# A change to a kernel

A Trainium2 kernel in raw Bass. Each change is traced through the code before it is run; then its result is given, and at the end why.

## The inputs

From the reference program:

~~~python
kernel_name = 'mk_decoder_preln_d1_seqx_r8_17dff2'
~~~

The reference program's inputs, by name, type and shape:

~~~text
x: float32 [8, 128, 512]
ctx_4096: float32 [8, 128, 512]
L0_attn_Wq: float32 [512, 4096]
L0_attn_Wk: float32 [512, 1024]
L0_attn_Wv: float32 [512, 1024]
L0_attn_Wo: float32 [4096, 512]
L0_xattn_Wq: float32 [128, 128]
L0_xattn_bq: float32 [128]
L0_xattn_Wk: float32 [128, 128]
L0_xattn_bk: float32 [128]
L0_xattn_Wv: float32 [128, 128]
L0_xattn_bv: float32 [128]
L0_xattn_proj_k: float32 [512, 32]
L0_xattn_proj_v: float32 [512, 32]
L0_xattn_Wm: float32 [128, 128]
L0_xattn_bm: float32 [128]
L0_ffn_A_w: float32 [512, 512]
L0_ffn_B_w: float32 [512, 512]
L0_ffn_Wq_w: float32 [16, 512]
L0_ffn_keys: float32 [64, 16]
~~~

## The kernel

This version passes the check below. Parts that the changes do not touch are left out, as marked.

~~~python
import concourse.bass as bass
import numpy as np
from concourse import mybir
from contextlib import ExitStack
F32 = mybir.dt.float32
F32R = mybir.dt.float32r
BF16 = mybir.dt.bfloat16
ALU = mybir.AluOpType
ACT = mybir.ActivationFunctionType
AX = mybir.AxisListType
P = 128
B = 8
HID = 512
C = HID // P
KVH = 8
GRP = 4
H = KVH * GRP
D = 128
WIN = 64
BLK = 32
NB = P // BLK
SPAN = WIN + BLK
LW = [BLK * (i + 1) for i in range(NB)]
LO = [sum(LW[:i]) for i in range(NB)]
LT = sum(LW)
HALF = B // 2
N = KVH * B
NQ = N // HALF
VR = 3
THETA = 10000.0
GATE_NORM = 16.0
EPS = 1e-5
BIG = 1e30
XH, XK = 16, 32
XD = P // XH
XJ = XH * XK // P
NT = HID // P
E_NUM, RANK, TOP_K, RDIM = 64, 8, 16, 16
SCALING = 2.0
K_ID, K_COS, K_SIN, K_MS, K_ML = 0, P, 2 * P, 3 * P, 3 * P + NB * SPAN
K_AB = K_ML + HID
K_ALL = K_AB + P + LT
# ... lines 43 to 69 left out
XG = XH // XJ
R_HM, R_GM = 0, XH
R_WQ = R_GM + XG
R_WK, R_WV, R_WM, R_B = R_WQ + P, R_WQ + 2 * P, R_WQ + 3 * P, R_WQ + 4 * P
R_ALL = R_B + 4
BY_HEAD = np.arange(P).reshape(XD, XH).T.reshape(P)
def head_masks():
    head = np.arange(P)[:, None] // XD
    return np.concatenate([head == np.arange(XH)[None, :], head % XG == np.arange(XG)[None, :]], 1).astype(np.float32)
# ... lines 79 to 93 left out
UNITS = weight_units()
SLOTS = 4
NUMBER = {u[:3]: i for i, u in enumerate(UNITS)}
LOADS = [2 if u[0] == "kv" else 1 for u in UNITS]
def landed(u):
    return 16 * sum(LOADS[v] for v in range(u % SLOTS, u + 1, SLOTS))
def units_at(n):
    return [i for i, u in enumerate(UNITS) if u[3] == n]
BASE = 16512
KB = 1024
# ... lines 104 to 106 left out
def program(nc, ctx, x, consts, small, ctxT, proj, keysT, Wr, Wq, Wk, Wv, Wo, AT, BT, out):
    sem = lambda n: ctx.enter_context(nc.semaphore(n))
    at = lambda n, s, o, d=F32: nc.alloc_sbuf_tensor_at(n, s, d, offset=BASE + o)
    taken = [0]
    def sb(name, shape, dtype=F32):
        size = int(np.prod(shape[1:])) * (2 if dtype == BF16 else 4)
        place = taken[0]
        taken[0] += -(-size // 32) * 32
        assert BASE + taken[0] <= 229344, (name, taken[0])
        return at(name, shape, place, dtype)
# ... lines 117 to 131 left out
    xs = sb("xs", [P, B, HID])
# ... lines 133 to 158 left out
    router = sb("router", [P, C, E_NUM])
# ... lines 160 to 182 left out
    mv3 = sb("mv3", [P, 2])
    ve3 = sb("ve3", [P, 1])
    ln3 = sb("ln3", [P, 1])
    y3 = sb("y3", [P, 1])
    nta3 = sb("nta3", [P, 1])
    ntb3 = sb("ntb3", [P, 1])
    rs3 = sb("rs3", [P, 1])
    xmx = sb("xmx", [P, 2, XH])
    xsm = sb("xsm", [P, 2, XH])
    xrz = sb("xrz", [P, 2, XH])
    top = sb("top", [P, 8])
# ... lines 194 to 196 left out
    grz = sb("grz", [P, 1])
# ... lines 198 to 201 left out
    gt = sb("gt", [P, E_NUM])
    hms = sb("hms", [P, XH])
    kvb = sb("kvb", [P, 2, XK])
    WQ, WOH = 32 * KB, 64 * KB
    FIN = 148 * KB
# ... lines 207 to 220 left out
    h3 = at("h3", [P, HID], WOH + 6 * KB)
    vbT = at("vbT", [P, 2, P], WOH + 8 * KB)
    h3T = at("h3T", [P, C, P], WOH + 12 * KB)
    zg = at("zg", [P, HID], WOH + 14 * KB)
    zs = at("zs", [P, HID], WOH + 16 * KB)
    fs = at("fs", [P, HID], WOH + 18 * KB)
    h3T_hi, h3T_lo, zgT_hi, zgT_lo = (at(n, [P, C, P], 96 * KB + 2 * KB * i, F32R)
                                      for i, n in enumerate(("h3T_hi", "h3T_lo", "zgT_hi", "zgT_lo")))
    fin = at("fin", [P, 2, HID], FIN)
    ident = cst[:, K_ID:K_ID + P]
    mask_w = cst[:, K_MS:K_MS + NB * SPAN]
    mask_l = cst[:, K_ML:K_ML + HID]
    wqT, wkT, wvT, wmT = (cs[:, o:o + P] for o in (R_WQ, R_WK, R_WV, R_WM))
# ... lines 234 to 236 left out
    bank = [ctx.enter_context(nc.psum_tensor(f"bank{i}", [P, HID], F32)) for i in range(8)]
    Qp, TQ, TE, Sp, Lp, PO, Wp, Kp = bank
    h_banks = [Sp, Lp, TQ, TE]
    b_query, b_mix, b_route, b_z = Qp, PO, Kp, Wp
    b_scores, b_turned, b_f = (TQ, TE), Sp, Lp
    x_in = [sem(f"x_in{b}") for b in range(B)]
    ident_in = sem("ident_in")
    consts_in = sem("consts_in")
# ... lines 245 to 343 left out
    xsub_ok = sem("xsub_ok")
# ... lines 345 to 354 left out
    moments3 = sem("moments3")
    ve3_ok = sem("ve3_ok")
    ln3_ok = sem("ln3_ok")
    y3_ok = sem("y3_ok")
    newton3 = sem("newton3")
    h3_ok = sem("h3_ok")
    h3T_ps = sem("h3T_ps")
    h3T_ok = sem("h3T_ok")
    h3T_lo_ok = sem("h3T_lo_ok")
    router_ok = sem("router_ok")
    rs_ps = sem("rs_ps")
    sc_ok = sem("sc_ok")
# ... lines 367 to 369 left out
    gate_steps = sem("gate_steps")
    z_ps = sem("z_ps")
    zs_ok = sem("zs_ok")
    fs_ok = sem("fs_ok")
    zg_ok = sem("zg_ok")
    zT_ps = sem("zT_ps")
    zT_ok = sem("zT_ok")
    zT_lo_ok = sem("zT_lo_ok")
    f_ps = sem("f_ps")
    fin_ok = sem("fin_ok")
    stored = [sem("stored0"), sem("stored1")]
    def spread(ap, n):
        return ap.unsqueeze(2).broadcast_to([ap.shape[0], ap.shape[1], n])
    def table(lo, n):
        return cst[:, lo:lo + D].unsqueeze(1).broadcast_to([P, n, D])
    def banded(to=SPAN):
        return pw[:, 0:NB * (P + BLK)].rearrange("p (i s) -> p i s", i=NB)[:, :, 0:to]
    def steps(n, lag):
        return 0 <= n - lag < N
# ... lines 389 to 393 left out
    def _(sp):
        def load(u):
            kind, k, c, _ = UNITS[u]
            if u >= SLOTS:
                sp.wait_ge(w_ok, u - SLOTS + 1)
            to = raw[:, u % SLOTS, :]
            if kind == "kv":
                to = to.rearrange("p (c d) -> p c d", c=2)
                for a, of in enumerate((Wk, Wv)):
                    rows = of[2 * c * P:(2 * c + 2) * P, k * D:(k + 1) * D]
                    sp.dma_start(to[:, :, a * D:(a + 1) * D], rows.rearrange("(c p) n -> p c n", p=P)).then_inc(raw_in[u % SLOTS], 16)
            elif kind == "o":
                sp.dma_start(to, Wo[(GRP * k + c) * P:(GRP * k + c + 1) * P, :]).then_inc(raw_in[u % SLOTS], 16)
            elif k < KVH:
                sp.dma_start(to, Wq[c * P:(c + 1) * P, k * GRP * D:(k + 1) * GRP * D]).then_inc(raw_in[u % SLOTS], 16)
            else:
                sp.dma_start(to, (AT, BT)[k - KVH][c * P:(c + 1) * P, :]).then_inc(raw_in[u % SLOTS], 16)
        for b in range(B):
            sp.dma_start(xs[:, b, :], x[b]).then_inc(x_in[b], 16)
            if b == 1:
                sp.dma_start(ident, consts[:, K_ID:K_ID + P]).then_inc(ident_in, 16)
            if b == HALF - 1:
                load(0)
                load(1)
        load(2)
        load(3)
        sp.dma_start(cst[:, K_COS:K_AB], consts[:, K_COS:K_AB]).then_inc(consts_in, 16)
        sp.dma_start(dec[:, B - 1, :], consts[:, K_AB:K_ALL]).then_inc(sums_in, 16)
        load(4)
        load(5)
        sp.dma_start(proj_sb[:, :, :], proj.rearrange("(c p) k -> p c k", p=P)).then_inc(ctx_in, 16)
        for c in range(NT):
            sp.dma_start(ctx_sb[:, c, :, :], ctxT[:, c * P:(c + 1) * P, :].rearrange("b p d -> p b d")).then_inc(ctx_in, 16)
        sp.dma_start(cs[:, :], small).then_inc(small_in, 16)
        sp.dma_start(wr[:, :], Wr).then_inc(router_in, 16)
        sp.dma_start(keys[:, :], keysT).then_inc(router_in, 16)
        for u in range(6, len(UNITS)):
            load(u)
        for b in range(B):
            sp.wait_ge(fin_ok, b + 1)
            sp.dma_start(out[b], fin[:, b % 2, :]).then_inc(stored[b % 2], 16)
        for done in stored:
            sp.wait_ge(done, 16 * B // 2)
    @block.tensor
    def _(pe):
        def of_token(b):
            return [[t[:, c, b * P:(b + 1) * P] for c in range(C)] for t in (hT_hi, hT_lo)]
# ... lines 441 to 580 left out
        def query(b):
            pe.wait_ge(h2_ok, b + 1)
            if b >= 2:
                pe.wait_ge(vbT_ok, b - 1)
            elif b == 1:
                pe.wait_ge(qx_ok, 1)
            else:
                pe.wait_ge(q_ok, N)
            pe.matmul(b_query[:, :], wqT, h2[:, b % 2, :], start=True, stop=True).then_inc(qx_ps, 1)
        def xscores(b, i):
            t = NT * b + i
            pe.wait_ge(qx_ok, b + 1)
            pe.wait_ge(kbd_ok, b + 1)
            if t == 0:
                pe.wait_ge(qrT_ok, N)
            if t == 1:
                pe.wait_ge(qdT_ok, N)
            if t >= 2:
                pe.wait_ge(xsub_ok, t - 1)
            pe.matmul(b_scores[t % 2][:, :], qx[:, b % 2, i * P:(i + 1) * P],
                      kbd[:, b % 2, :, :].rearrange("p h k -> p (h k)"), start=True, stop=True).then_inc(xs_ps, 1)
# ... lines 602 to 669 left out
        def xtranspose(t):
            pe.wait_ge(xn_ok, t + 1)
            if t:
                pe.wait_ge(xt_ok, t)
            else:
                pe.wait_ge(ssub_ok, N)
            for j in range(XJ):
                mm = pe.transpose(b_turned[:, j * P:(j + 1) * P],
                                  ex[:, t % 3, :, :].rearrange("p h k -> p (h k)")[:, j * P:(j + 1) * P], ident)
            mm.then_inc(xt_ps, 1)
        def vtranspose(b):
            pe.wait_ge(vbd_ok, b + 1)
            pe.wait_ge(qx_ok, min(b + 2, B))
            pe.transpose(b_query[:, 0:P], vbd[:, :, :].rearrange("p h k -> p (h k)"), ident).then_inc(vbT_ps, 1)
        def xmix(b):
            pe.wait_ge(xt_ok, NT * b + NT)
            pe.wait_ge(vbT_ok, b + 1)
            if b:
                pe.wait_ge(x2_ok, b)
            else:
                pe.wait_ge(ob_ok, N)
            for j in range(XJ):
                own = slice(j * P // XJ, (j + 1) * P // XJ)
                mm = pe.matmul(b_mix[own, :], vbT[:, b % 2, own], pxT[:, b % 2, j, :], start=True, stop=True)
            mm.then_inc(xv_ps, 1)
        def xout(b):
            pe.wait_ge(xo_ok, b + 1)
            pe.matmul(b_mix[:, :], wmT, xo[:, :], start=True, stop=True).then_inc(wm_ps, 1)
        def tokens(b):
            pe.wait_ge(h3_ok, b + 1)
            if b:
                pe.wait_ge(sc_ok, b)
            else:
                pe.wait_ge(dec_ok, N)
            for c in range(C):
                mm = pe.transpose(b_route[:, c * P:(c + 1) * P], h3[:, c * P:(c + 1) * P], ident)
            mm.then_inc(h3T_ps, 1)
        def router_scores(b):
            pe.wait_ge(h3T_ok, b + 1)
            for c in range(C):
                mm = pe.matmul(b_route[:, 0:E_NUM], h3T[:, c, :], router[:, c, :], start=(c == 0), stop=(c == C - 1))
            mm.then_inc(rs_ps, 1)
        def high_part(to, hi, a):
            for c in range(C):
                pe.matmul(to[:, :], hi[:, c, :], wq_hi[a][:, c, :], start=(c == 0), stop=False)
        def low_parts(to, hi, lo, a):
            for c in range(C):
                pe.matmul(to[:, :], hi[:, c, :], wq_lo[a][:, c, :], start=False, stop=False)
            for c in range(C):
                mm = pe.matmul(to[:, :], lo[:, c, :], wq_hi[a][:, c, :], start=False, stop=(c == C - 1))
            return mm
        def begin_down(b):
            if b:
                pe.wait_ge(zT_lo_ok, b)
            else:
                pe.wait_ge(w_ok, NUMBER["q", KVH, C - 1] + 1)
                pe.wait_ge(x1_ok, N)
            pe.wait_ge(h3T_ok, b + 1)
            high_part(b_z, h3T_hi, 0)
        def end_down(b):
            pe.wait_ge(h3T_lo_ok, b + 1)
            low_parts(b_z, h3T_hi, h3T_lo, 0).then_inc(z_ps, 1)
        def turn(b):
            pe.wait_ge(zg_ok, b + 1)
            for c in range(C):
                mm = pe.transpose(b_z[:, c * P:(c + 1) * P], zg[:, c * P:(c + 1) * P], ident)
            mm.then_inc(zT_ps, 1)
        def begin_up(b):
            if b:
                pe.wait_ge(fs_ok, b)
            else:
                pe.wait_ge(lin_ok, N)
                pe.wait_ge(bt_ok, C)
            pe.wait_ge(zT_ok, b + 1)
            high_part(b_f, zgT_hi, 1)
        def end_up(b):
            pe.wait_ge(zT_lo_ok, b + 1)
            low_parts(b_f, zgT_hi, zgT_lo, 1).then_inc(f_ps, 1)
        for s in range(B + 3):
            fa, fb = s - 2, s - 3
            attends, mixes, routes, leaves = s < B, 1 <= s <= B, 0 <= fa < B, 0 <= fb
            if 1 <= s < B:
                xscores(s, 0)
            if mixes:
                xtranspose(NT * s - 2)
            if leaves:
                end_down(fb)
            if 1 <= s < B - 1:
                query(s + 1)
            if 1 <= s < B:
                xscores(s, 1)
            if mixes:
                xtranspose(NT * s - 1)
            if routes:
                tokens(fa)
            if leaves:
                turn(fb)
            if attends:
                vtranspose(s)
            if mixes:
                xmix(s - 1)
            if attends:
                xscores(s, 2)
                xtranspose(NT * s)
            if routes:
                router_scores(fa)
            if mixes:
                xout(s - 1)
            if leaves:
                begin_up(fb)
            if attends:
                xscores(s, 3)
                xtranspose(NT * s + 1)
            if leaves:
                end_up(fb)
            if routes:
                begin_down(fa)
    @block.scalar
    def _(act):
        act.preload_act_table_set("natural_log_exp_and_others")
        def rsqrt(g):
            of = slice(g * HALF, (g + 1) * HALF)
            act.wait_ge(var_ok, g + 1)
            act.activation(lnv[:, of], veps[:, of], ACT.Ln).then_inc(lnv_ok, 1)
            act.wait_ge(lnv_ok, g + 1)
            act.activation(rstd[:, of], lnv[:, of], ACT.Exp, scale=-0.5).then_inc(std_ok, 1)
        def hi_h(b):
            act.wait_ge(hT_ps, b + 1)
            act.activation(hT_hi[:, :, b * P:(b + 1) * P], h_banks[b % 4][:, :].rearrange("p (c t) -> p c t", c=C),
                           ACT.Copy).then_inc(hT_ok, 1)
        def hi(u):
            kind, k, c, _ = UNITS[u]
            act.wait_ge(raw_in[u % SLOTS], landed(u))
            source = raw[:, u % SLOTS, :]
            if kind == "kv":
                if k >= 1:
                    act.wait_ge(kv_ps, 4 * k)
                act.activation(wkv_hi[:, 2 * c:2 * c + 2, :], source.rearrange("p (c d) -> p c d", c=2), ACT.Copy).then_inc(hi_ok, 1)
            elif kind == "o":
                if k >= 2:
                    act.wait_ge(w_ps, B * (k - 1))
                if k == 1:
                    act.wait_ge(hT_ps, B)
                    act.wait_ge(router_ok, 1)
                act.activation(wo_hi[k % 2][:, c, :], source, ACT.Copy).then_inc(hi_ok, 1)
            else:
                if k >= 2:
                    act.wait_ge(q_ps, B * (k - 1))
                if k == 1:
                    act.wait_ge(cp_ps, 1)
                act.activation(wq_hi[k % 2][:, c, :], source, ACT.Copy).then_inc(hi_ok, 1)
# ... lines 821 to 903 left out
        def rsqrt2(g):
            of = slice(g * HALF, (g + 1) * HALF)
            act.wait_ge(ve2_ok, g + 1)
            act.activation(ln2[:, of], ve2[:, of], ACT.Ln).then_inc(ln2_ok, 1)
            act.wait_ge(ln2_ok, g + 1)
            act.activation(y2[:, of], ln2[:, of], ACT.Exp, scale=-0.5).then_inc(y2_ok, 1)
        def copy_query(b):
            act.wait_ge(qx_ps, b + 1)
            if b >= 2:
                act.wait_ge(xs_ps, NT * (b - 1))
            act.activation(qx[:, b % 2, :], b_query[:, :], ACT.Identity, bias=bq).then_inc(qx_ok, 1)
        def xexp(t):
            act.wait_ge(xsub_ok, t + 1)
            act.activation(ex[:, t % 3, :, :], ex[:, t % 3, :, :], ACT.Exp).then_inc(xexp_ok, 1)
# ... lines 918 to 1008 left out
            if n == N + 2:
                xexp(1)
        rsqrt2(1)
        def rsqrt3(b):
            act.wait_ge(ve3_ok, b + 1)
            act.activation(ln3[:, :], ve3[:, :], ACT.Ln).then_inc(ln3_ok, 1)
            act.wait_ge(ln3_ok, b + 1)
            act.activation(y3[:, :], ln3[:, :], ACT.Exp, scale=-0.5).then_inc(y3_ok, 1)
        def copy_xt(b, i):
            t = NT * b + i
            act.wait_ge(xt_ps, t + 1)
            if b >= 2:
                act.wait_ge(xv_ps, b - 1)
            act.activation(pxT[:, b % 2, :, i * P:(i + 1) * P], b_turned[:, :].rearrange("p (j n) -> p j n", j=XJ),
                           ACT.Copy).then_inc(xt_ok, 1)
        def copy_vT(b):
            act.wait_ge(vbT_ps, b + 1)
            if b >= 2:
                act.wait_ge(xv_ps, b - 1)
            act.activation(vbT[:, b % 2, :], b_query[:, 0:P], ACT.Copy).then_inc(vbT_ok, 1)
        def copy_mix(b):
            act.wait_ge(xv_ps, b + 1)
            if b:
                act.wait_ge(wm_ps, b)
            act.activation(xo[:, :], b_mix[:, :], ACT.Copy).then_inc(xo_ok, 1)
        def copy_h3T(b):
            act.wait_ge(h3T_ps, b + 1)
            if b:
                act.wait_ge(z_ps, b)
                act.wait_ge(h3T_lo_ok, b)
            turned = b_route[:, :].rearrange("p (c t) -> p c t", c=C)
            act.activation(h3T_hi[:, :, :], turned, ACT.Copy)
            act.activation(h3T[:, :, :], turned, ACT.Copy).then_inc(h3T_ok, 1)
        def copy_router_scores(b):
            act.wait_ge(rs_ps, b + 1)
            if b:
                act.wait_ge(marks, 4 * b - 2)
            act.activation(sc[:, :], b_route[:, 0:E_NUM], ACT.Copy).then_inc(sc_ok, 1)
        def exp_router(b):
            act.wait_ge(nt_ok, b + 1)
            if b:
                act.wait_ge(gate_steps, 3 * b - 2)
            act.activation(esc[:, :], sc[:, :], ACT.Exp, bias=ntop[:, 0:1]).then_inc(es_ok, 1)
        def copy_zT(b):
            act.wait_ge(zT_ps, b + 1)
            if b:
                act.wait_ge(f_ps, b)
            act.activation(zgT_hi[:, :, :], b_z[:, :].rearrange("p (c t) -> p c t", c=C), ACT.Copy).then_inc(zT_ok, 1)
        def copy_z(b):
            act.wait_ge(z_ps, b + 1)
            if b:
                act.wait_ge(zg_ok, b)
            act.wait_ge(gate_steps, 3 * b + 3)
            act.activation(zs[:, :], b_z[:, :], ACT.Copy, scale=grz[:, 0:1]).then_inc(zs_ok, 1)
        def copy_f(b):
            act.wait_ge(f_ps, b + 1)
            if b:
                act.wait_ge(fin_ok, b)
            act.activation(fs[:, :], b_f[:, :], ACT.Copy, scale=SCALING).then_inc(fs_ok, 1)
        for s in range(B + 4):
            fa, fb, fc = s - 2, s - 3, s - 4
            attends, mixes, routes, leaves = s < B, 1 <= s <= B, 0 <= fa < B, 0 <= fb < B
            if mixes:
                copy_xt(s - 1, 2)
            if fc >= 0:
                copy_f(fc)
            if routes:
                rsqrt3(fa)
            if 1 <= s < B:
                xexp(NT * s)
            if leaves:
                copy_z(fb)
            if 1 <= s < B - 1:
                copy_query(s + 1)
            if mixes:
                copy_xt(s - 1, 3)
            if routes:
                copy_h3T(fa)
            if leaves:
                copy_zT(fb)
            if 1 <= s < B:
                xexp(NT * s + 1)
            if attends:
                copy_vT(s)
            if mixes:
                copy_mix(s - 1)
            if attends:
                copy_xt(s, 0)
            if routes:
                copy_router_scores(fa)
            if attends:
                xexp(NT * s + 2)
            if attends:
                copy_xt(s, 1)
            if routes:
                exp_router(fa)
            if attends:
                xexp(NT * s + 3)
            if s == 0:
                for u in units_at(N):
                    hi(u)
    @block.vector
    def _(dve):
        def variances(g):
            for b in range(g * HALF, (g + 1) * HALF):
                dve.wait_ge(x_in[b], 16)
                dve.bn_stats(stats[:, b, :], xs[:, b, :]).then_inc(stats_ok, 1)
                dve.wait_ge(stats_ok, b + 1)
                dve.bn_aggr(mv[:, b, :], stats[:, b, :]).then_inc(mv_ok, 1)
            of = slice(g * HALF, (g + 1) * HALF)
            dve.wait_ge(mv_ok, HALF * g + HALF)
            dve.tensor_scalar(veps[:, of], mv[:, of, 1], EPS, None, ALU.add).then_inc(var_ok, 1)
        def normalise(g):
            of = slice(g * HALF, (g + 1) * HALF)
# ... lines 1123 to 1126 left out
            dve.wait_ge(newton_ok, 4 * g + 2)
            dve.tensor_scalar(newt[:, of], newt[:, of], -0.5, 1.5, ALU.mult, ALU.add).then_inc(newton_ok, 1)
            dve.wait_ge(newton_ok, 4 * g + 3)
            dve.tensor_tensor(rstd[:, of], rstd[:, of], newt[:, of], ALU.mult).then_inc(newton_ok, 1)
# ... lines 1131 to 1243 left out
        def newton(g):
            of = slice(g * HALF, (g + 1) * HALF)
            dve.wait_ge(y2_ok, g + 1)
            dve.tensor_tensor(nt2[:, of], y2[:, of], y2[:, of], ALU.mult).then_inc(newton2, 1)
            dve.wait_ge(newton2, 3 * g + 1)
            dve.tensor_tensor(nt2[:, of], nt2[:, of], ve2[:, of], ALU.mult).then_inc(newton2, 1)
            dve.wait_ge(newton2, 3 * g + 2)
            dve.tensor_scalar(nt2[:, of], nt2[:, of], -0.5, 1.5, ALU.mult, ALU.add).then_inc(newton2, 1)
            dve.wait_ge(newton2, 3 * g + 3)
            dve.tensor_tensor(rs2[:, of], y2[:, of], nt2[:, of], ALU.mult).then_inc(rs2_ok, 1)
        def normalise2(b):
            dve.wait_ge(rs2_ok, b // HALF + 1)
            if b == 0:
                dve.wait_ge(q_ps, N)
            if b >= 2:
                dve.wait_ge(qx_ps, b - 1)
            dve.tensor_scalar(h2[:, b % 2, :], xs[:, b, :], mv2[:, b, 0:1], rs2[:, b:b + 1], ALU.subtract,
                              ALU.mult).then_inc(h2_ok, 1)
# ... lines 1262 to 1267 left out
        def context_keys():
            dve.wait_ge(kvb_ok, 2)
            dve.wait_ge(kvx_ps, 1)
            for a in range(2):
                dve.tensor_tensor(kvx[:, a, :, :], Wp[:, a * B * XK:(a + 1) * B * XK].rearrange("p (b k) -> p b k", b=B),
                                  kvb[:, a, :].unsqueeze(1).broadcast_to([P, B, XK]), ALU.add).then_inc(kvx_ok, 1)
        def xmax(t):
            dve.wait_ge(xs_ps, t + 1)
            dve.tensor_reduce(xmx[:, t % 2, :], b_scores[t % 2][:, :].rearrange("p (h k) -> p h k", h=XH), AX.X,
                              ALU.max).then_inc(xmax_ok, 1)
            dve.wait_ge(xmax_ok, t + 1)
            if t >= 3:
                dve.wait_ge(xt_ps, t - 2)
            dve.tensor_tensor(ex[:, t % 3, :, :], b_scores[t % 2][:, :].rearrange("p (h k) -> p h k", h=XH),
                              spread(xmx[:, t % 2, :], XK), ALU.subtract).then_inc(xsub_ok, 1)
        dve.memset(krT[:, :, 0:WIN], 0.0).then_inc(pads_ok, 1)
        dve.memset(pw[:, :], 0.0).then_inc(pads_ok, 1)
        variances(0)
        normalise(0)
# ... lines 1287 to 1357 left out
        variance(1)
        def xsum(t):
            dve.wait_ge(xexp_ok, t + 1)
            dve.tensor_reduce(xsm[:, t % 2, :], ex[:, t % 3, :, :], AX.X, ALU.add).then_inc(xsum_ok, 1)
            dve.wait_ge(xsum_ok, t + 1)
            if t >= 2:
                dve.wait_ge(xn_ok, t - 1)
            dve.reciprocal(xrz[:, t % 2, :], xsm[:, t % 2, :]).then_inc(xrz_ok, 1)
        def second_residual(b):
            dve.wait_ge(wm_ps, b + 1)
            dve.scalar_tensor_tensor(out=xs[:, b, :], in0=b_mix[:, :], scalar=bm, in1=xs[:, b, :], op0=ALU.add,
                                     op1=ALU.add).then_inc(x2_ok, 1)
        def stats3(b):
            dve.wait_ge(x2_ok, b + 1)
            dve.bn_stats(st3[:, :], xs[:, b, :]).then_inc(moments3, 1)
            dve.wait_ge(moments3, 2 * b + 1)
            dve.bn_aggr(mv3[:, :], st3[:, :]).then_inc(moments3, 1)
            dve.wait_ge(moments3, 2 * b + 2)
            dve.tensor_scalar(ve3[:, :], mv3[:, 1:2], EPS, None, ALU.add).then_inc(ve3_ok, 1)
        def normalise3(b):
            dve.wait_ge(y3_ok, b + 1)
            dve.scalar_tensor_tensor(out=nta3[:, :], in0=y3[:, :], scalar=ve3[:, 0:1], in1=y3[:, :], op0=ALU.mult,
                                     op1=ALU.mult).then_inc(newton3, 1)
            dve.wait_ge(newton3, 3 * b + 1)
            dve.tensor_scalar(ntb3[:, :], nta3[:, :], -0.5, 1.5, ALU.mult, ALU.add).then_inc(newton3, 1)
            dve.wait_ge(newton3, 3 * b + 2)
            dve.tensor_tensor(rs3[:, :], y3[:, :], ntb3[:, :], ALU.mult).then_inc(newton3, 1)
            dve.wait_ge(newton3, 3 * b + 3)
            if b:
                dve.wait_ge(h3T_ps, b)
            dve.tensor_scalar(h3[:, :], xs[:, b, :], mv3[:, 0:1], rs3[:, 0:1], ALU.subtract, ALU.mult).then_inc(h3_ok, 1)
        def choose_mark(b):
            dve.wait_ge(sc_ok, b + 1)
            dve.max(top[:, :], sc[:, :]).then_inc(marks, 1)
            dve.wait_ge(marks, 4 * b + 1)
            dve.match_replace(out=sc1[:, :], in_to_replace=top[:, :], in_values=sc[:, :], imm_value=-3e38).then_inc(marks, 1)
            dve.tensor_scalar(ntop[:, :], top[:, 0:1], -1.0, None, ALU.mult).then_inc(nt_ok, 1)
            dve.wait_ge(marks, 4 * b + 2)
            dve.max(top2[:, :], sc1[:, :]).then_inc(marks, 1)
            dve.wait_ge(marks, 4 * b + 3)
            dve.match_replace(out=sc2[:, :], in_to_replace=top2[:, :], in_values=sc1[:, :],
                              imm_value=-3e38).then_inc(marks, 1)
        def choose_gate(b):
            dve.wait_ge(marks, 4 * b + 4)
            dve.wait_ge(es_ok, b + 1)
            if b:
                dve.wait_ge(zg_ok, b)
            dve.scalar_tensor_tensor(out=gt[:, :], in0=sc2[:, :], scalar=-2e38, in1=esc[:, :], op0=ALU.is_lt,
                                     op1=ALU.mult).then_inc(gate_steps, 1)
            dve.wait_ge(gate_steps, 3 * b + 1)
            dve.tensor_reduce(gsum[:, :], gt[:, :], AX.X, ALU.add).then_inc(gate_steps, 1)
            dve.wait_ge(gate_steps, 3 * b + 2)
            dve.reciprocal(grz[:, :], gsum[:, :]).then_inc(gate_steps, 1)
        def lo_zT(b):
            dve.wait_ge(zT_ok, b + 1)
            if b:
                dve.wait_ge(f_ps, b)
            dve.tensor_tensor(zgT_lo[:, :, :], b_z[:, :].rearrange("p (c t) -> p c t", c=C),
                              zgT_hi[:, :, :].bitcast(F32), ALU.subtract).then_inc(zT_lo_ok, 1)
        for s in range(B + 3):
            fa, fb = s - 2, s - 3
            attends, mixes, routes, leaves = s < B, 1 <= s <= B, 0 <= fa < B, 0 <= fb
            if leaves:
                choose_gate(fb)
            if 1 <= s < B:
                xmax(NT * s)
            if mixes:
                xsum(NT * s - 1)
            if routes:
                normalise3(fa)
            if 1 <= s < B:
                xmax(NT * s + 1)
            if attends:
                xsum(NT * s)
            if s == 0:
                newton(1)
            if s + 2 < B:
                normalise2(s + 2)
            if leaves:
                lo_zT(fb)
            if attends:
                xmax(NT * s + 2)
                xsum(NT * s + 1)
            if routes:
                choose_mark(fa)
            if attends:
                xmax(NT * s + 3)
                xsum(NT * s + 2)
            if mixes:
                second_residual(s - 1)
                stats3(s - 1)
    @block.gpsimd
    def _(pool):
        def swapped_sin(src, to, n):
            for a in range(2):
                half, other = slice(a * (D // 2), (a + 1) * (D // 2)), slice((1 - a) * (D // 2), (2 - a) * (D // 2))
                sin = cst[:, K_SIN + a * (D // 2):K_SIN + (a + 1) * (D // 2)].unsqueeze(1).broadcast_to([P, n, D // 2])
                op = pool.tensor_tensor(to[:, :, half], src[:, :, other], sin, ALU.mult)
            return op
        def rotate_q(n):
# ... lines 1458 to 1465 left out
            pool.wait_ge(qrope_b, n + 1)
            pool.tensor_tensor(qr[:, :, :], qr[:, :, :], qswap[:, :, :], ALU.add).then_inc(qrope_ok, 1)
        def normalise_q(n):
            pool.wait_ge(qrz_ok, n + 1)
            pool.tensor_tensor(eq[:, :, :], eq[:, :, :], spread(qrz[:, :], D), ALU.mult).then_inc(qnorm_ok, 1)
        def normalise_p(n):
            pool.wait_ge(srz_ok, n + 1)
            pool.tensor_tensor(banded(), banded(), spread(srz[:, :], SPAN), ALU.mult).then_inc(p_ok, 1)
        def rotate_k_cos(m):
            pool.wait_ge(kall_ok, 2 * m + 2)
# ... lines 1476 to 1494 left out
        def own_keys(b):
            if b >= 2:
                pool.wait_ge(xs_ps, NT * (b - 1))
            pool.tensor_tensor(kbd[:, b % 2, :, :], kvx[:, 0, b, :].unsqueeze(1).broadcast_to([P, XH, XK]),
                               spread(hms[:, :], XK), ALU.mult).then_inc(kbd_ok, 1)
# ... lines 1500 to 1538 left out
        def own_values(b):
            if b:
                pool.wait_ge(vbT_ps, b)
            pool.tensor_tensor(vbd[:, :, :], kvx[:, 1, b, :].unsqueeze(1).broadcast_to([P, XG, XK]),
                               spread(gmask, XK), ALU.mult).then_inc(vbd_ok, 1)
        def split_up(c):
            u = NUMBER["q", KVH + 1, c]
            pool.wait_ge(hi_ok, u + 1)
            pool.tensor_tensor(wq_lo[1][:, c, :], raw[:, u % SLOTS, :], wq_hi[1][:, c, :].bitcast(F32),
                               ALU.subtract).then_inc(bt_ok, 1)
        def lo_h3T(b):
            pool.wait_ge(h3T_ok, b + 1)
            if b:
                pool.wait_ge(z_ps, b)
            pool.tensor_tensor(h3T_lo[:, :, :], h3T[:, :, :], h3T_hi[:, :, :].bitcast(F32),
                               ALU.subtract).then_inc(h3T_lo_ok, 1)
        def xnorm(t):
            pool.wait_ge(xrz_ok, t + 1)
            pool.tensor_tensor(ex[:, t % 3, :, :], ex[:, t % 3, :, :], spread(xrz[:, t % 2, :], XK),
                               ALU.mult).then_inc(xn_ok, 1)
        def gated(b):
            pool.wait_ge(zs_ok, b + 1)
            pool.wait_ge(gate_steps, 3 * b + 1)
            if b:
                pool.wait_ge(zT_ps, b)
            pool.tensor_tensor(zg[:, :].rearrange("p (e r) -> p e r", r=RANK),
                               zs[:, :].rearrange("p (e r) -> p e r", r=RANK),
                               spread(gt[:, :], RANK), ALU.mult).then_inc(zg_ok, 1)
        def finish(b):
            pool.wait_ge(fs_ok, b + 1)
            if b >= 2:
                pool.wait_ge(stored[b % 2], 16 * (b // 2))
            pool.tensor_tensor(fin[:, b % 2, :], fs[:, :], xs[:, b, :], ALU.add).then_inc(fin_ok, 1)
        own_values(0)
        for s in range(B + 4):
            fa, fb, fc = s - 2, s - 3, s - 4
            attends, mixes, routes, leaves = s < B, 1 <= s <= B, 0 <= fa < B, 0 <= fb < B
            if mixes:
                xnorm(NT * s - 1)
            if leaves:
                gated(fb)
            if s == 1:
                split_up(0)
            if attends:
                xnorm(NT * s)
            if fc >= 0:
                finish(fc)
            if routes:
                lo_h3T(fa)
            if s == 1:
                split_up(1)
            if attends:
                xnorm(NT * s + 1)
            if s + 1 < B:
                own_keys(s + 1)
            if s == 1:
                split_up(2)
            if attends:
                xnorm(NT * s + 2)
            if s + 1 < B:
                own_values(s + 1)
            if s == 1:
                split_up(3)
def kernel(**inputs):
    import numpy as _np
    import concourse.bacc as _bacc
    from concourse import mybir as _mybir
# ... lines 1606 to 1608 left out
    X = "L0_xattn_"
# ... lines 1610 to 1624 left out
    for name, a in ins.items():
        a = _np.ascontiguousarray(a)
        arrays[f"in_{name}"] = a
        args.append(nc.dram_tensor(f"in_{name}", a.shape, _mybir.dt.from_np(a.dtype), kind="ExternalInput").ap())
    args.append(nc.dram_tensor("out_x", (B, P, HID), _mybir.dt.float32, kind="ExternalOutput").ap())
# ... lines 1630 to 1633 left out
~~~

## The check

Each version is built for the chip and then run in the instruction-level simulator with its race detector on. The run must end, and the outputs must be finite and agree with the reference within bounds. A version can fail by a data race, a semaphore race, a deadlock, NaN or inf, wrong values, a read of memory that it has not written, or a refusal by the build. The simulator fills memory that was never written with NaN and refuses most reads of bytes that still belong to an earlier tile. The race detector takes semaphore waits and drains, with what follows from them, as order. Queue order serves between TensorE's matmuls and transposes, except in the row-tile case below; on another engine it does not order a compute instruction's write after an earlier compute instruction's read, whatever the distance. It also counts as data races, when nothing orders them, two engines on one PSUM bank and 32-partition quadrant, reads included; two matmuls from different row tiles of one tiling mode into one bank and quadrant; and two Pool instructions in which different Q7 cores both read or both write the same 16 partitions, the cores being counted from each operand's start partition. A wait on an engine's compute instruction covers its earlier compute instructions. Most reads of SBUF or PSUM bytes last written under another tensor's name are refused, padding included.

## Change 1, to the kernel above

~~~diff
--- before.py
+++ after.py
@@ -187,6 +187,10 @@
     nta3 = sb("nta3", [P, 1])
     ntb3 = sb("ntb3", [P, 1])
     rs3 = sb("rs3", [P, 1])
+    nm3 = sb("nm3", [P, 1])
+    ntc3 = sb("ntc3", [P, 1])
+    shift3 = sb("shift3", [P, 1])
+    c15 = sb("c15", [P, 1])
     xmx = sb("xmx", [P, 2, XH])
     xsm = sb("xsm", [P, 2, XH])
     xrz = sb("xrz", [P, 2, XH])
@@ -227,6 +231,14 @@
     h3T_hi, h3T_lo, zgT_hi, zgT_lo = (at(n, [P, C, P], 96 * KB + 2 * KB * i, F32R)
                                       for i, n in enumerate(("h3T_hi", "h3T_lo", "zgT_hi", "zgT_lo")))
     fin = at("fin", [P, 2, HID], FIN)
+    h3T_end = at("h3T_end", [P, C, P], WOH + 20 * KB)
+    h3T_hi_end, h3T_lo_end, zgT_hi_end, zgT_lo_end = (
+        at(n, [P, C, P], WOH + (22 + 2 * i) * KB, F32R)
+        for i, n in enumerate(("h3T_hi_end", "h3T_lo_end", "zgT_hi_end", "zgT_lo_end")))
+    END = B - 1
+    h3T_of = [h3T] * END + [h3T_end]
+    h3T_hi_of, h3T_lo_of = [h3T_hi] * END + [h3T_hi_end], [h3T_lo] * END + [h3T_lo_end]
+    zgT_hi_of, zgT_lo_of = [zgT_hi] * END + [zgT_hi_end], [zgT_lo] * END + [zgT_lo_end]
     ident = cst[:, K_ID:K_ID + P]
     mask_w = cst[:, K_MS:K_MS + NB * SPAN]
     mask_l = cst[:, K_ML:K_ML + HID]
@@ -238,7 +250,8 @@
     Qp, TQ, TE, Sp, Lp, PO, Wp, Kp = bank
     h_banks = [Sp, Lp, TQ, TE]
     b_query, b_mix, b_route, b_z = Qp, PO, Kp, Wp
-    b_scores, b_turned, b_f = (TQ, TE), Sp, Lp
+    b_scores, b_turned = (TQ, TE), Sp
+    z_of, f_of = [b_z] * END + [TQ], [Lp] * END + [TE]
     x_in = [sem(f"x_in{b}") for b in range(B)]
     ident_in = sem("ident_in")
     consts_in = sem("consts_in")
@@ -356,10 +369,15 @@
     ve3_ok = sem("ve3_ok")
     ln3_ok = sem("ln3_ok")
     y3_ok = sem("y3_ok")
-    newton3 = sem("newton3")
+    norm3 = sem("norm3")
+    c15_ok = sem("c15_ok")
+    h3T_lo_end_ok = sem("h3T_lo_end_ok")
+    zg_end_ok = sem("zg_end_ok")
+    fin_end_ok = sem("fin_end_ok")
     h3_ok = sem("h3_ok")
     h3T_ps = sem("h3T_ps")
     h3T_ok = sem("h3T_ok")
+    h3T_hi_ok = sem("h3T_hi_ok")
     h3T_lo_ok = sem("h3T_lo_ok")
     router_ok = sem("router_ok")
     rs_ps = sem("rs_ps")
@@ -430,7 +448,10 @@
         for u in range(6, len(UNITS)):
             load(u)
         for b in range(B):
-            sp.wait_ge(fin_ok, b + 1)
+            if b < END:
+                sp.wait_ge(fin_ok, b + 1)
+            else:
+                sp.wait_ge(fin_end_ok, 1)
             sp.dma_start(out[b], fin[:, b % 2, :]).then_inc(stored[b % 2], 16)
         for done in stored:
             sp.wait_ge(done, 16 * B // 2)
@@ -707,7 +728,7 @@
         def router_scores(b):
             pe.wait_ge(h3T_ok, b + 1)
             for c in range(C):
-                mm = pe.matmul(b_route[:, 0:E_NUM], h3T[:, c, :], router[:, c, :], start=(c == 0), stop=(c == C - 1))
+                mm = pe.matmul(b_route[:, 0:E_NUM], h3T_of[b][:, c, :], router[:, c, :], start=(c == 0), stop=(c == C - 1))
             mm.then_inc(rs_ps, 1)
         def high_part(to, hi, a):
             for c in range(C):
@@ -719,71 +740,97 @@
                 mm = pe.matmul(to[:, :], lo[:, c, :], wq_hi[a][:, c, :], start=False, stop=(c == C - 1))
             return mm
         def begin_down(b):
-            if b:
+            if b == END:
+                pe.wait_ge(xsub_ok, NT * B - 1)
+            elif b:
                 pe.wait_ge(zT_lo_ok, b)
             else:
                 pe.wait_ge(w_ok, NUMBER["q", KVH, C - 1] + 1)
                 pe.wait_ge(x1_ok, N)
             pe.wait_ge(h3T_ok, b + 1)
-            high_part(b_z, h3T_hi, 0)
+            high_part(z_of[b], h3T_hi_of[b], 0)
         def end_down(b):
-            pe.wait_ge(h3T_lo_ok, b + 1)
-            low_parts(b_z, h3T_hi, h3T_lo, 0).then_inc(z_ps, 1)
+            if b < END:
+                pe.wait_ge(h3T_lo_ok, b + 1)
+            else:
+                pe.wait_ge(h3T_lo_end_ok, 1)
+            low_parts(z_of[b], h3T_hi_of[b], h3T_lo_of[b], 0).then_inc(z_ps, 1)
         def turn(b):
-            pe.wait_ge(zg_ok, b + 1)
+            if b < END:
+                pe.wait_ge(zg_ok, b + 1)
+            else:
+                pe.wait_ge(zg_end_ok, 1)
             for c in range(C):
-                mm = pe.transpose(b_z[:, c * P:(c + 1) * P], zg[:, c * P:(c + 1) * P], ident)
+                mm = pe.transpose(z_of[b][:, c * P:(c + 1) * P], zg[:, c * P:(c + 1) * P], ident)
             mm.then_inc(zT_ps, 1)
         def begin_up(b):
-            if b:
+            if b == END:
+                pe.wait_ge(xsub_ok, NT * B)
+            elif b:
                 pe.wait_ge(fs_ok, b)
             else:
                 pe.wait_ge(lin_ok, N)
                 pe.wait_ge(bt_ok, C)
             pe.wait_ge(zT_ok, b + 1)
-            high_part(b_f, zgT_hi, 1)
+            high_part(f_of[b], zgT_hi_of[b], 1)
         def end_up(b):
             pe.wait_ge(zT_lo_ok, b + 1)
-            low_parts(b_f, zgT_hi, zgT_lo, 1).then_inc(f_ps, 1)
-        for s in range(B + 3):
+            low_parts(f_of[b], zgT_hi_of[b], zgT_lo_of[b], 1).then_inc(f_ps, 1)
+        for s in range(B):
             fa, fb = s - 2, s - 3
-            attends, mixes, routes, leaves = s < B, 1 <= s <= B, 0 <= fa < B, 0 <= fb
-            if 1 <= s < B:
+            if s:
                 xscores(s, 0)
-            if mixes:
                 xtranspose(NT * s - 2)
-            if leaves:
+            if fb >= 0:
                 end_down(fb)
-            if 1 <= s < B - 1:
+            if 1 <= s < END:
                 query(s + 1)
-            if 1 <= s < B:
+            if s:
                 xscores(s, 1)
-            if mixes:
                 xtranspose(NT * s - 1)
-            if routes:
+            if fa >= 0:
                 tokens(fa)
-            if leaves:
+            if fb >= 0:
                 turn(fb)
-            if attends:
-                vtranspose(s)
-            if mixes:
+            vtranspose(s)
+            if s:
                 xmix(s - 1)
-            if attends:
-                xscores(s, 2)
-                xtranspose(NT * s)
-            if routes:
+            xscores(s, 2)
+            xtranspose(NT * s)
+            if fa >= 0:
                 router_scores(fa)
-            if mixes:
+            if s:
                 xout(s - 1)
-            if leaves:
+            if fb >= 0:
                 begin_up(fb)
-            if attends:
-                xscores(s, 3)
-                xtranspose(NT * s + 1)
-            if leaves:
+            xscores(s, 3)
+            xtranspose(NT * s + 1)
+            if fb >= 0:
                 end_up(fb)
-            if routes:
+            if fa >= 0:
                 begin_down(fa)
+        xtranspose(NT * B - 2)
+        end_down(END - 2)
+        xtranspose(NT * B - 1)
+        tokens(END - 1)
+        turn(END - 2)
+        xmix(END)
+        router_scores(END - 1)
+        xout(END)
+        begin_up(END - 2)
+        end_up(END - 2)
+        begin_down(END - 1)
+        tokens(END)
+        end_down(END - 1)
+        router_scores(END)
+        begin_down(END)
+        end_down(END)
+        turn(END - 1)
+        turn(END)
+        begin_up(END - 1)
+        end_up(END - 1)
+        begin_up(END)
+        end_up(END)
     @block.scalar
     def _(act):
         act.preload_act_table_set("natural_log_exp_and_others")
@@ -1009,11 +1056,25 @@
             if n == N + 2:
                 xexp(1)
         rsqrt2(1)
-        def rsqrt3(b):
+        def normalise3(b):
             act.wait_ge(ve3_ok, b + 1)
-            act.activation(ln3[:, :], ve3[:, :], ACT.Ln).then_inc(ln3_ok, 1)
-            act.wait_ge(ln3_ok, b + 1)
-            act.activation(y3[:, :], ln3[:, :], ACT.Exp, scale=-0.5).then_inc(y3_ok, 1)
+            act.activation(ln3[:, :], ve3[:, :], ACT.Ln).then_inc(norm3, 1)
+            act.wait_ge(norm3, 7 * b + 1)
+            act.activation(y3[:, :], ln3[:, :], ACT.Exp, scale=-0.5).then_inc(norm3, 1)
+            act.wait_ge(norm3, 7 * b + 2)
+            act.activation(nta3[:, :], y3[:, :], ACT.Copy, scale=ve3[:, 0:1]).then_inc(norm3, 1)
+            act.wait_ge(norm3, 7 * b + 3)
+            act.activation(ntb3[:, :], nta3[:, :], ACT.Copy, scale=y3[:, 0:1]).then_inc(norm3, 1)
+            act.wait_ge(norm3, 7 * b + 4)
+            act.activation(ntc3[:, :], ntb3[:, :], ACT.Identity, scale=-0.5, bias=c15[:, 0:1]).then_inc(norm3, 1)
+            act.wait_ge(norm3, 7 * b + 5)
+            act.activation(rs3[:, :], y3[:, :], ACT.Copy, scale=ntc3[:, 0:1]).then_inc(norm3, 1)
+            act.wait_ge(norm3, 7 * b + 6)
+            act.activation(shift3[:, :], nm3[:, :], ACT.Copy, scale=rs3[:, 0:1]).then_inc(norm3, 1)
+            act.wait_ge(norm3, 7 * b + 7)
+            if b:
+                act.wait_ge(h3T_ps, b)
+            act.activation(h3[:, :], xs[:, b, :], ACT.Identity, scale=rs3[:, 0:1], bias=shift3[:, 0:1]).then_inc(h3_ok, 1)
         def copy_xt(b, i):
             t = NT * b + i
             act.wait_ge(xt_ps, t + 1)
@@ -1033,12 +1094,12 @@
             act.activation(xo[:, :], b_mix[:, :], ACT.Copy).then_inc(xo_ok, 1)
         def copy_h3T(b):
             act.wait_ge(h3T_ps, b + 1)
-            if b:
+            if 0 < b < END:
                 act.wait_ge(z_ps, b)
                 act.wait_ge(h3T_lo_ok, b)
             turned = b_route[:, :].rearrange("p (c t) -> p c t", c=C)
-            act.activation(h3T_hi[:, :, :], turned, ACT.Copy)
-            act.activation(h3T[:, :, :], turned, ACT.Copy).then_inc(h3T_ok, 1)
+            act.activation(h3T_hi_of[b][:, :, :], turned, ACT.Copy).then_inc(h3T_hi_ok, 1)
+            act.activation(h3T_of[b][:, :, :], turned, ACT.Copy).then_inc(h3T_ok, 1)
         def copy_router_scores(b):
             act.wait_ge(rs_ps, b + 1)
             if b:
@@ -1051,9 +1112,9 @@
             act.activation(esc[:, :], sc[:, :], ACT.Exp, bias=ntop[:, 0:1]).then_inc(es_ok, 1)
         def copy_zT(b):
             act.wait_ge(zT_ps, b + 1)
-            if b:
+            if 0 < b < END:
                 act.wait_ge(f_ps, b)
-            act.activation(zgT_hi[:, :, :], b_z[:, :].rearrange("p (c t) -> p c t", c=C), ACT.Copy).then_inc(zT_ok, 1)
+            act.activation(zgT_hi_of[b][:, :, :], z_of[b][:, :].rearrange("p (c t) -> p c t", c=C), ACT.Copy).then_inc(zT_ok, 1)
         def copy_z(b):
             act.wait_ge(z_ps, b + 1)
             if b:
@@ -1064,49 +1125,62 @@
             act.wait_ge(f_ps, b + 1)
             if b:
                 act.wait_ge(fin_ok, b)
-            act.activation(fs[:, :], b_f[:, :], ACT.Copy, scale=SCALING).then_inc(fs_ok, 1)
-        for s in range(B + 4):
+            act.activation(fs[:, :], f_of[b][:, :], ACT.Copy, scale=SCALING).then_inc(fs_ok, 1)
+        for s in range(B):
             fa, fb, fc = s - 2, s - 3, s - 4
-            attends, mixes, routes, leaves = s < B, 1 <= s <= B, 0 <= fa < B, 0 <= fb < B
-            if mixes:
+            if s:
                 copy_xt(s - 1, 2)
             if fc >= 0:
                 copy_f(fc)
-            if routes:
-                rsqrt3(fa)
-            if 1 <= s < B:
+            if fa >= 0:
+                normalise3(fa)
+            if s:
                 xexp(NT * s)
-            if leaves:
+            if fb >= 0:
                 copy_z(fb)
-            if 1 <= s < B - 1:
+            if 1 <= s < END:
                 copy_query(s + 1)
-            if mixes:
+            if s:
                 copy_xt(s - 1, 3)
-            if routes:
+            if fa >= 0:
                 copy_h3T(fa)
-            if leaves:
+            if fb >= 0:
                 copy_zT(fb)
-            if 1 <= s < B:
+            if s:
                 xexp(NT * s + 1)
-            if attends:
-                copy_vT(s)
-            if mixes:
+            copy_vT(s)
+            if s:
                 copy_mix(s - 1)
-            if attends:
-                copy_xt(s, 0)
-            if routes:
+            copy_xt(s, 0)
+            if fa >= 0:
                 copy_router_scores(fa)
-            if attends:
-                xexp(NT * s + 2)
-            if attends:
-                copy_xt(s, 1)
-            if routes:
+            xexp(NT * s + 2)
+            copy_xt(s, 1)
+            if fa >= 0:
                 exp_router(fa)
-            if attends:
-                xexp(NT * s + 3)
+            xexp(NT * s + 3)
             if s == 0:
                 for u in units_at(N):
                     hi(u)
+        copy_xt(END, 2)
+        copy_f(END - 3)
+        normalise3(END - 1)
+        copy_z(END - 2)
+        copy_xt(END, 3)
+        copy_h3T(END - 1)
+        copy_mix(END)
+        copy_zT(END - 2)
+        copy_router_scores(END - 1)
+        normalise3(END)
+        exp_router(END - 1)
+        copy_f(END - 2)
+        copy_h3T(END)
+        copy_z(END - 1)
+        copy_router_scores(END)
+        exp_router(END)
+        copy_zT(END - 1)
+        copy_zT(END)
+        copy_f(END - 1)
     @block.vector
     def _(dve):
         def variances(g):
@@ -1280,6 +1354,7 @@
                 dve.wait_ge(xt_ps, t - 2)
             dve.tensor_tensor(ex[:, t % 3, :, :], b_scores[t % 2][:, :].rearrange("p (h k) -> p h k", h=XH),
                               spread(xmx[:, t % 2, :], XK), ALU.subtract).then_inc(xsub_ok, 1)
+        dve.memset(c15[:, :], 1.5).then_inc(c15_ok, 1)
         dve.memset(krT[:, :, 0:WIN], 0.0).then_inc(pads_ok, 1)
         dve.memset(pw[:, :], 0.0).then_inc(pads_ok, 1)
         variances(0)
@@ -1370,22 +1445,14 @@
         def stats3(b):
             dve.wait_ge(x2_ok, b + 1)
             dve.bn_stats(st3[:, :], xs[:, b, :]).then_inc(moments3, 1)
-            dve.wait_ge(moments3, 2 * b + 1)
+            dve.wait_ge(moments3, 3 * b + 1)
             dve.bn_aggr(mv3[:, :], st3[:, :]).then_inc(moments3, 1)
-            dve.wait_ge(moments3, 2 * b + 2)
+            dve.wait_ge(moments3, 3 * b + 2)
+            if b:
+                dve.wait_ge(norm3, 7 * b)
+            dve.tensor_scalar(nm3[:, :], mv3[:, 0:1], -1.0, None, ALU.mult).then_inc(moments3, 1)
+            dve.wait_ge(moments3, 3 * b + 3)
             dve.tensor_scalar(ve3[:, :], mv3[:, 1:2], EPS, None, ALU.add).then_inc(ve3_ok, 1)
-        def normalise3(b):
-            dve.wait_ge(y3_ok, b + 1)
-            dve.scalar_tensor_tensor(out=nta3[:, :], in0=y3[:, :], scalar=ve3[:, 0:1], in1=y3[:, :], op0=ALU.mult,
-                                     op1=ALU.mult).then_inc(newton3, 1)
-            dve.wait_ge(newton3, 3 * b + 1)
-            dve.tensor_scalar(ntb3[:, :], nta3[:, :], -0.5, 1.5, ALU.mult, ALU.add).then_inc(newton3, 1)
-            dve.wait_ge(newton3, 3 * b + 2)
-            dve.tensor_tensor(rs3[:, :], y3[:, :], ntb3[:, :], ALU.mult).then_inc(newton3, 1)
-            dve.wait_ge(newton3, 3 * b + 3)
-            if b:
-                dve.wait_ge(h3T_ps, b)
-            dve.tensor_scalar(h3[:, :], xs[:, b, :], mv3[:, 0:1], rs3[:, 0:1], ALU.subtract, ALU.mult).then_inc(h3_ok, 1)
         def choose_mark(b):
             dve.wait_ge(sc_ok, b + 1)
             dve.max(top[:, :], sc[:, :]).then_inc(marks, 1)
@@ -1410,42 +1477,65 @@
             dve.reciprocal(grz[:, :], gsum[:, :]).then_inc(gate_steps, 1)
         def lo_zT(b):
             dve.wait_ge(zT_ok, b + 1)
-            if b:
+            if 0 < b < END:
                 dve.wait_ge(f_ps, b)
-            dve.tensor_tensor(zgT_lo[:, :, :], b_z[:, :].rearrange("p (c t) -> p c t", c=C),
-                              zgT_hi[:, :, :].bitcast(F32), ALU.subtract).then_inc(zT_lo_ok, 1)
-        for s in range(B + 3):
+            dve.tensor_tensor(zgT_lo_of[b][:, :, :], z_of[b][:, :].rearrange("p (c t) -> p c t", c=C),
+                              zgT_hi_of[b][:, :, :].bitcast(F32), ALU.subtract).then_inc(zT_lo_ok, 1)
+        def lo_h3T_end():
+            dve.wait_ge(h3T_hi_ok, B)
+            dve.tensor_tensor(h3T_lo_end[:, :, :], b_route[:, :].rearrange("p (c t) -> p c t", c=C),
+                              h3T_hi_end[:, :, :].bitcast(F32), ALU.subtract).then_inc(h3T_lo_end_ok, 1)
+        def gated_end():
+            dve.wait_ge(z_ps, B)
+            dve.wait_ge(gate_steps, 3 * B)
+            dve.wait_ge(zT_ps, END)
+            dve.scalar_tensor_tensor(out=zg[:, :].rearrange("p (e r) -> p e r", r=RANK),
+                                     in0=z_of[END][:, :].rearrange("p (e r) -> p e r", r=RANK), scalar=grz[:, 0:1],
+                                     in1=spread(gt[:, :], RANK), op0=ALU.mult, op1=ALU.mult).then_inc(zg_end_ok, 1)
+        def finish_end():
+            dve.wait_ge(f_ps, B)
+            dve.wait_ge(stored[END % 2], 16 * (END // 2))
+            dve.scalar_tensor_tensor(out=fin[:, END % 2, :], in0=f_of[END][:, :], scalar=SCALING, in1=xs[:, END, :],
+                                     op0=ALU.mult, op1=ALU.add).then_inc(fin_end_ok, 1)
+        for s in range(B):
             fa, fb = s - 2, s - 3
-            attends, mixes, routes, leaves = s < B, 1 <= s <= B, 0 <= fa < B, 0 <= fb
-            if leaves:
+            if fb >= 0:
                 choose_gate(fb)
-            if 1 <= s < B:
+            if s:
                 xmax(NT * s)
-            if mixes:
                 xsum(NT * s - 1)
-            if routes:
-                normalise3(fa)
-            if 1 <= s < B:
+            if s:
                 xmax(NT * s + 1)
-            if attends:
-                xsum(NT * s)
+            xsum(NT * s)
             if s == 0:
                 newton(1)
             if s + 2 < B:
                 normalise2(s + 2)
-            if leaves:
+            if fb >= 0:
                 lo_zT(fb)
-            if attends:
-                xmax(NT * s + 2)
-                xsum(NT * s + 1)
-            if routes:
+            xmax(NT * s + 2)
+            xsum(NT * s + 1)
+            if fa >= 0:
                 choose_mark(fa)
-            if attends:
-                xmax(NT * s + 3)
-                xsum(NT * s + 2)
-            if mixes:
+            xmax(NT * s + 3)
+            xsum(NT * s + 2)
+            if s:
                 second_residual(s - 1)
                 stats3(s - 1)
+        choose_gate(END - 2)
+        xsum(NT * B - 1)
+        lo_zT(END - 2)
+        second_residual(END)
+        stats3(END)
+        choose_mark(END - 1)
+        choose_gate(END - 1)
+        lo_h3T_end()
+        choose_mark(END)
+        choose_gate(END)
+        gated_end()
+        lo_zT(END - 1)
+        lo_zT(END)
+        finish_end()
     @block.gpsimd
     def _(pool):
         def swapped_sin(src, to, n):
@@ -1570,35 +1660,38 @@
                 pool.wait_ge(stored[b % 2], 16 * (b // 2))
             pool.tensor_tensor(fin[:, b % 2, :], fs[:, :], xs[:, b, :], ALU.add).then_inc(fin_ok, 1)
         own_values(0)
-        for s in range(B + 4):
+        for s in range(B):
             fa, fb, fc = s - 2, s - 3, s - 4
-            attends, mixes, routes, leaves = s < B, 1 <= s <= B, 0 <= fa < B, 0 <= fb < B
-            if mixes:
+            if s:
                 xnorm(NT * s - 1)
-            if leaves:
+            if fb >= 0:
                 gated(fb)
             if s == 1:
                 split_up(0)
-            if attends:
-                xnorm(NT * s)
+            xnorm(NT * s)
             if fc >= 0:
                 finish(fc)
-            if routes:
+            if fa >= 0:
                 lo_h3T(fa)
             if s == 1:
                 split_up(1)
-            if attends:
-                xnorm(NT * s + 1)
+            xnorm(NT * s + 1)
             if s + 1 < B:
                 own_keys(s + 1)
             if s == 1:
                 split_up(2)
-            if attends:
-                xnorm(NT * s + 2)
+            xnorm(NT * s + 2)
             if s + 1 < B:
                 own_values(s + 1)
             if s == 1:
                 split_up(3)
+        xnorm(NT * B - 1)
+        gated(END - 2)
+        finish(END - 3)
+        lo_h3T(END - 1)
+        finish(END - 2)
+        gated(END - 1)
+        finish(END - 1)
 def kernel(**inputs):
     import numpy as _np
     import concourse.bacc as _bacc
~~~

### Trace

1. Hunks in order.
- SBUF: `nm3`, `ntc3`, `shift3`, `c15` are new [P,1] tiles. `h3T_end` goes at WOH+20 KB and four `_end` tiles at WOH+22 to 30 KB. The `*_of` lists choose them for b = 7.
- PSUM: `z_of` gives TQ and `f_of` gives TE for b = 7.
- Semaphores: `norm3`, `c15_ok`, `h3T_lo_end_ok`, `zg_end_ok`, `fin_end_ok`, `h3T_hi_ok` come in; `newton3` goes out.
- SP: the last store waits on `fin_end_ok`.
- PE: `router_scores`, `begin_down`, `end_down`, `turn`, `begin_up`, `end_up` use the lists; the tail is unrolled.
- ACT: `normalise3` replaces `rsqrt3`; `copy_h3T` increments after each of its two activations; `copy_zT` and `copy_f` use the lists; tail unrolled.
- DVE: `c15` memset, `stats3` with three `moments3` steps, `lo_h3T_end`, `gated_end`, `finish_end`; tail unrolled.
- Pool: tail unrolled, without the b = 7 `lo_h3T`, `gated`, `finish`.

2. Space. The small tiles add 4 × 32 = 128 bytes. The end tiles cover 84 to 86 KB and 86 to 94 KB above BASE. `fs` ends at 84 KB and `h3T_hi` starts at 96 KB, so the printed neighbours are clear. The earlier owners of 84 to 94 KB are in left-out lines. Each end tile is fully written (`h3T_hi_of[b][:, :, :]` and likewise) before its read, under its own name.

3. Is `c15` read before it is written? Nobody waits on `c15_ok`. ACT's `normalise3(0)` waits `ve3_ok` ≥ 1, an increment by a later DVE instruction, and a wait covers that engine's earlier ones. The memset is therefore ordered before the read.

4. `norm3` counts. For b = 0, waits 1 to 7 follow seven increments; b = 3 starts at 22 and ends at 28; b = 7 ends at 56. Each ACT step waits for its producer. Overwriting `rs3` for b+1 follows a wait on 7(b+1)+5, which covers the earlier `h3` activation. `h3` itself waits `h3T_ps` ≥ b. The Newton arithmetic gives y·(1.5 − 0.5·v·y²), and `xs*rs + (−mean*rs)` equals the old expression. The Trainium skill's ScalarE page allows scale and bias as per-partition pointers.

5. `stats3`. `moments3` gains 3 per b: waits 1,2,3, then 10,11,12 for b = 3, then 22,23,24 for b = 7. `nm3` and `ve3` for b are written after `norm3` ≥ 7b, when ACT has finished reading the previous values. For b = 1, DVE at s = 2 waits for 7, which ACT reaches through `normalise3(0)` at s = 2, fed by `ve3_ok` = 1 from s = 1. No cycle there.

6. Tail progress. PE `tokens(6)` needs `h3_ok` 7 and `sc_ok` 6, both available. `turn(5)` needs `gated(5)`, which needs `copy_z(5)`, which needs `choose_gate(5)`, first on DVE. `begin_up(5)` needs `copy_f(4)` and `copy_zT(5)`. `copy_zT(5)` follows `copy_mix(7)`, whose `xv_ps` 8 comes earlier on PE. `tokens(7)` needs `sc_ok` 7 and `h3_ok` 8. The latter needs `stats3(7)` after `xout(7)`, which comes before `begin_up(5)`. `end_down(7)` needs `lo_h3T_end`, behind `choose_gate(6)`, which has `es_ok` 7 and `zg_ok` 6. `gated_end` needs `zT_ps` 7 from `turn(6)`, ahead of `turn(7)`. `copy_f(6)` needs `fin_ok` 6 from `finish(5)`. The chain completes.

7. Banks TQ and TE. The last score in TQ is t = 30, and `begin_down(7)` waits `xsub_ok` ≥ 31. The last in TE is t = 31, and `begin_up(7)` waits for 32. Both DVE passes over those banks are finished by then. `gated_end` has one PSUM input and one SBUF input, which is legal, and it waits `z_ps` ≥ 8. `finish_end` waits `f_ps` ≥ 8 and `stored[1]` ≥ 48, which is three completed stores. These close.

8. Bank Kp (`b_route`) for b = 7: is the new DVE read alone on it? ACT runs
`act.activation(h3T_hi_of[b]..., turned, ACT.Copy).then_inc(h3T_hi_ok, 1)` and then
`act.activation(h3T_of[b]..., turned, ACT.Copy).then_inc(h3T_ok, 1)`.
Both read Kp in full. DVE runs `dve.wait_ge(h3T_hi_ok, B)` and then reads `b_route[:, :]`. Value 8 is reached by the first activation alone. The second has raised only `h3T_ok`, for which DVE does not wait. ACT has no wait on DVE between the two copies, so ACT's second read and DVE's read of Kp are unordered on all four quadrants. The Trainium skill's PSUM page says ScalarE and VectorE reads colliding on one bank and quadrant raise an error, reads included.

9. Does any earlier DVE wait order it? `choose_gate(6)` waits `es_ok` 7, from `exp_router(6)`, before `copy_h3T(7)` on ACT. Nothing there covers the second copy.

10. The same DVE read against PE. PE `router_scores(7)` writes `b_route[:, 0:E_NUM]` after only `pe.wait_ge(h3T_ok, b + 1)` = 8. The wait on `h3T_lo_end_ok` stands in `end_down(7)`, which PE issues after `router_scores(7)` and `begin_down(7)`. Between `tokens(7)` and `router_scores(7)` there is only `end_down(6)`, waiting for Pool's `h3T_lo_ok` 7. The matmul can thus overwrite 64 columns of Kp while DVE still reads the transposed tokens. In the old code this pass was on Pool, reading the SBUF copies `h3T` and `h3T_hi`, and did not need such a wait.

11. Other users of Kp: `tokens(7)` itself waits `sc_ok` 7 and completes before `h3T_hi_ok` 8 through `h3T_ps`, so that side is ordered. `copy_router_scores(7)` waits `rs_ps` 8, which still does not include the DVE read.

12. Weighing. `lo_h3T_end` conflicts with ACT's second copy and with PE's router matmul, and no chain of waits orders either pair. This holds on any schedule the detector considers. Altered low parts could follow from the PE overwrite, but the missing order is met first. No deadlock, build fault or unwritten read appeared in the printed lines. The forecast is a data race on PSUM bank Kp at the last token block.

Verdict before the run: it fails with a data race (chance of passing: 3 in 100).

### Result

The version failed with a data race.

~~~text
PsumBankConflict: PSUM bank conflict (core 0): DVE READ(bank7) and the earlier Activation READ(bank7) both use PSUM bank 7, partitions 0-31, and nothing orders them: the earlier instruction is Activation instruction #1123 and engine DVE is only synchronized with Activation instructions through #1122.
Prior Instruction I-9034 : ACT Activation out=[dt.float32@h3T_end_164_set:[[512, 128], [1, 512]]] in=[dt.float32@bank7_set:[[512, 128], [1, 512]], 0, 1, 0] func=ActivationFunctionType.Copy  update:S[h3T_ok]++1
Current Instruction I-12250 : DVE TensorTensor wait:S[h3T_hi_ok]>=8 out=[dt.float32r@h3T_lo_end_166_set:[[512, 128], [1, 512]]] in=[dt.float32@bank7_set:[[512, 128], [1, 512]], dt.float32@h3T_hi_end_165_set:[[512, 128], [1, 512]]] op=AluOpType.subtract  update:S[h3T_lo_end_ok]++1
~~~

## Trying a fix

Step 8 found it: bank7 is Kp, #1123 is ACT's copy into `h3T_end`, and DVE is synchronized only through #1122, the `h3T_hi_end` copy. Step 10's PE overwrite has the same root. Subtracting from `h3T_end` after `h3T_ok` takes DVE off Kp altogether, curing both.

~~~diff
--- before.py
+++ after.py
@@ -1483,6 +1483,6 @@
                               zgT_hi_of[b][:, :, :].bitcast(F32), ALU.subtract).then_inc(zT_lo_ok, 1)
         def lo_h3T_end():
-            dve.wait_ge(h3T_hi_ok, B)
-            dve.tensor_tensor(h3T_lo_end[:, :, :], b_route[:, :].rearrange("p (c t) -> p c t", c=C),
+            dve.wait_ge(h3T_ok, B)
+            dve.tensor_tensor(h3T_lo_end[:, :, :], h3T_end[:, :, :],
                               h3T_hi_end[:, :, :].bitcast(F32), ALU.subtract).then_inc(h3T_lo_end_ok, 1)
         def gated_end():
~~~

`h3T_ok` at 8 comes from ACT's second copy and covers the first, so both SBUF inputs are written. DVE no longer touches Kp, and the router matmul already waits for 8. The wait adds no cycle: `copy_h3T(7)` needs only `tokens(7)`. The values equal the transposed tokens. What remains is a fault later in the tail that the first stop hid; the printed waits on TQ, TE, `zg` and `fin` close. Chance of passing: 88 in 100.

The patched version passed the check.

The run confirms the cure: with `h3T_end` as input, `lo_h3T_end` stays off Kp, and the check passes; the patched version was not run on a chip. It gives up the direct PSUM read and the chance to start before ACT's second copy. "`copy_h3T(7)` needs only `tokens(7)`" holds for its own wait; in ACT's queue `copy_f(5)` also stands ahead, with `f_ps` 6 and `fin_ok` 5. `h3T_hi_ok` is now raised without a waiter.

## Why change 1 failed

The check's rule decides: two engines on one PSUM bank and 32-partition quadrant need an order, reads included. Before the change `lo_h3T` waited for `h3T_ok` at every b, and its inputs lay in SBUF.

A chip would likely be harmed too (not run). Once the first copy ends, both reads are free to run; the Trainium skill's PSUM page reports mostly wrong data from such overlapping reads.

The trace in hindsight. The forecast was right. Step 8 decided it: "Value 8 is reached by the first activation alone" names the pair that the message prints.

The recount agrees: `moments3` waits of 10 to 12 for b = 3 and 22 to 24 for b = 7, `norm3` ending at 56, `xsub_ok` at 31 and 32, `stored[1]` at 48.

Step 2 left the earlier owners of 84 to 94 KB to left-out lines. The patched version keeps those addresses and passes, which settles that doubt for this check.

Step 10 named a second fault, the router matmul's overwrite, which by the code is real. The message does not report it. In the patched version it is gone, because the overwritten bank is no longer what DVE reads.

To carry over. When a pass is moved to another engine and made to read PSUM instead of an SBUF copy, list every access by another engine to the same bank and quadrant, reads included, and check that waits order each of them before or after the moved pass, the last of several reads and the next matmul into the bank among them.
